# A change to a kernel

A Trainium2 kernel in raw Bass. Each change is traced through the code before it is run; then its result is given, and at the end why.

## The inputs

The reference program's inputs, by name, type and shape:

~~~text
L0_attn_x: float32 [1, 2048, 128]
L0_attn_wq: float32 [128, 128]
L0_attn_w_down: float32 [128, 64]
L0_attn_wk_up: float32 [64, 128]
L0_attn_wv_up: float32 [64, 128]
L0_attn_wo: float32 [128, 128]
L0_ffn_in_proj_w: float32 [384, 128]
L0_ffn_in_proj_b: float32 [384]
L0_ffn_out_proj_w: float32 [128, 128]
L0_ffn_out_proj_b: float32 [128]
L0_ffn_ln1_g: float32 [128]
L0_ffn_ln1_b: float32 [128]
L0_ffn_ln2_g: float32 [128]
L0_ffn_ln2_b: float32 [128]
L0_ffn_wg: float32 [128, 8]
L0_ffn_w1: float32 [8, 128, 512]
L0_ffn_b1: float32 [8, 512]
L0_ffn_w2: float32 [8, 512, 128]
L0_ffn_b2: float32 [8, 128]
~~~

## The kernel

This version passes the check below. Parts that the changes do not touch are left out, as marked.

~~~python
from contextlib import ExitStack
import numpy as np
import concourse.bass as bass
from concourse import mybir
from concourse.alu_op_type import AluOpType as ALU
ACT = mybir.ActivationFunctionType
AX = mybir.AxisListType.X
F32 = mybir.dt.float32
BF16 = mybir.dt.bfloat16
I32 = mybir.dt.int32
P = 128
D = 128
S = 2048
T = S // P
G = 4
GT = T // G
GW = GT * P
E = 8
FF = 512
FC = FF // P
CAP = S // E
H = 16
HD = D // H
NG = 4
GH = H // NG
PAGE = 32
PAGES = S // PAGE
EPS = 1e-5
SCALE = float(HD) ** -0.5
SAFE = 40.0
MASKED = -1e30
Q_PIECE = (2, 0, 0, 0, 1, 1)
K_PIECE = (0, 1, 0, 2, 0, 1)
HALF = P // 2
PAIRS = H // 2
SHIFT_ROW = len(Q_PIECE) * HD
MASK_ROW = SHIFT_ROW + 3
PER_TILE = P // PAGE
USED = MASK_ROW + GT * (PER_TILE - 1)
VW = HD + 1
VC = 32
assert USED <= HALF
def score_units(c):
    whole = [(0, 1), (2, 3)]
    units = []
    for j in range(GT * c):
        units.append([[[(h, j, GW * c, GW, 0)] for h in pair] for pair in whole])
    j, q = GT * c, GW * c
    units.append([[[(h, j, q, 4 * P, 0)] for h in pair] for pair in whole])
    units.append([[[(h, j + 1, q + P, 3 * P, 0), (h, j + 3, q + 3 * P, P, 3 * P)] for h in pair] for pair in whole])
    units.append([[[(h, j + 2, q + 2 * P, 2 * P, 0), (h + 2, j + 2, q + 2 * P, 2 * P, 2 * P)] for h in (0, 1)]])
    return units
BLOCKS = [(c, g) for c in range(G) for g in range(NG)]
GROUPS = [(k, group) for k, (c, _) in enumerate(BLOCKS) for group in score_units(c)]
UNITS = [(k, m, banks) for m, (k, group) in enumerate(GROUPS) for banks in group]
FIRST_UNIT = [min(n for n, unit in enumerate(UNITS) if unit[1] == m) for m in range(len(GROUPS))]
LAST_UNIT = [max(n for n, unit in enumerate(UNITS) if unit[1] == m) for m in range(len(GROUPS))]
LAST_GROUP = [max(m for m, group in enumerate(GROUPS) if group[0] == k) for k in range(len(BLOCKS))]
SLOTS = 3
PB = 8
OB = 2
LAG = 2
TE = GT * E
EARLY = G - 1
SLOT_AT = {1: (1, 3, 5), 2: (1, 3, 5, 9), 3: (1, 3, 6, 9, 12)}
SLOT_GROUPS = [min(m for m in range(len(GROUPS)) if GROUPS[m][0] == k) + at
               for k in range(NG, len(BLOCKS)) for at in SLOT_AT[BLOCKS[k][0]]]
EARLY_STEPS = [(step, i) for g in range(EARLY)
               for step, i in [(s, g) for s in "OAPCLRKB"] + [(s, t) for t in range(GT * g, GT * (g + 1)) for s in "HE"]]
assert len(SLOT_GROUPS) >= len(EARLY_STEPS)
EARLY_AT = list(zip(SLOT_GROUPS, EARLY_STEPS))
EARLY_BANK = {step: 7 - GROUPS[m][0] % OB for m, step in EARLY_AT}
EXP_AFTER = {LAST_UNIT[m] + SLOTS + 2: i for m, (step, i) in EARLY_AT if step == "L"}
ORDER = (
    {
        "pe": "A0 W0 A1 P0 P1 D0 C0 D1 D2 L0 A2 C1 P2 R0 A3 D3 P3 K0 D4 L1 D5 D6 D7 R1 H0 K1 C2 C3 B0 E0 E1 L2 "
              "E2 E3 B1 R2 E4 E5 K2 E6 E7 L3 B2 E8 E9 R3 E10 E11 K3 E12 E13 B3 E14 T0 E15 T1 T2 T3",
        "act": "A0 A1 M0 M1 C0 L0 A2 C1 A3 D0 K0 M2 L1 M3 D1 K1 C2 C3 B0 E0 E1 E2 L2 E3 B1 E4 E5 K2 V0 E6 E7 L3 "
               "B2 S0 E8 E9 E10 E11 K3 E12 V1 E13 B3 E14 T0 E15 V2 S1 T1 S2 T2 S3 T3",
        "dve": "X0 X1 W0 X2 P0 P1 X3 L0 R0 P2 K0 P3 L1 R1 D0 K1 H0 E0 E1 L2 E2 R2 E3 K2 Z0 E4 E5 F0 L3 E6 E7 R3 "
               "E8 E9 K3 Z1 E10 E11 E12 F1 E13 Z2 E14 E15 F2 Z3 F3",
        "pool": "X0 X1 X2 P0 P1 X3 D0 B0 B1 B2 B3 P2 P3 E0 E1 E2 E3 Z0 E4 E5 F0 E6 E7 E8 E9 Z1 E10 E11 E12 E13 Z2 "
                "F1 E14 E15 F2 Z3 F3",
    },
    {
        "pe": "O3 A3 P3 C3 L3 R3 K3 B3 E12 E13 E14 E15",
        "act": "A3 M3 C3 L3 K3 B3 E12 E13 E14 E15",
        "dve": "O3 X3 P3 L3 R3 K3 E12 E13 E14 E15 Z3 F3",
        "pool": "X3 P3 B3 E12 E13 E14 E15 Z3",
    },
)
def steps(n, engine):
    return [(word[0], int(word[1:])) for word in ORDER[n][engine].split()]
def build(nc, a, out):
    with ExitStack() as ctx:
        def sb(name, shape, dt=F32):
            return ctx.enter_context(nc.sbuf_tensor(name, shape, dt))
        def sem(name):
            return ctx.enter_context(nc.semaphore(name))
        ps = ctx.enter_context(nc.psum_tensor("ps", [P, 8, 512], F32))
        ident = sb("ident", [P, P])
        tri_bf = sb("tri_bf", [P, 2, P], BF16)
# ... lines 103 to 108 left out
        g1c = sb("g1c", [P, 2])
# ... lines 110 to 118 left out
        x_tm = sb("x_tm", [P, T, D])
        trio = sb("trio", [P, 3 * S])
        xT = trio[:, 0:S]
# ... lines 122 to 137 left out
        def rows(k):
            return arena[:, S * k:S * (k + 1)].rearrange("p (t d) -> p t d", d=D)
# ... lines 140 to 142 left out
        y1T = arena[:, 4 * S:5 * S], trio[:, S:2 * S]
# ... lines 144 to 183 left out
        piece_dram = nc.dram_tensor("piece_dram", [2, len(Q_PIECE), HD, 2, PAIRS, S], BF16).ap()
        shift_dram = nc.dram_tensor("shift_dram", [H, S], F32).ap()
        row_dram = nc.dram_tensor("row_dram", [H, S], BF16).ap()
        shift3_dram = nc.dram_tensor("shift3_dram", [3, H, S], BF16).ap()
# ... lines 188 to 194 left out
        ln_part, ln_stats, ln_var, ln_rstd, ln_offset, normed = ([sem(f"{n}_{kind}") for kind in ("rows", "ln1", "ln2", "attn")]
            for n in ("ln_part", "ln_stats", "ln_var", "ln_rstd", "ln_offset", "normed"))
        turned, copied = ([sem(f"{n}_{kind}") for kind in ("rows", "y1", "out", "attn")] for n in ("turned", "copied"))
        mha_mm, mha_read, logit_mm = sem("mha_mm"), sem("mha_read"), sem("logit_mm")
        max_ready, kept, high_mm, low_mm = (sem(n) for n in ("max_ready", "kept", "high_mm", "low_mm"))
        route, logit_sub, exp_ready, pick_ready, place_mm, coef_ready, coef_mm, coefT_ready = (sem(n) for n in
            ("route", "logit_sub", "exp_ready", "pick_ready", "place_mm", "coef_ready", "coef_mm", "coefT_ready"))
# ... lines 202 to 205 left out
        x_new = [sem(f"x_new_{after}") for after in ("ffn0", "attn", "ffn1")]
# ... lines 207 to 218 left out
        ROWS, LN1, LN2, ATTN = range(4)
        Y1, OUT = 1, 2
        CHAIN, BIAS, MISC = 4, 6, 7
        def cols(g):
            return slice(GW * g, GW * (g + 1))
        def bank_tiles(b):
            return ps[:, b, :].rearrange("p (t d) -> p t d", d=D)
        def rows_of(v, n=GT):
            return v.unsqueeze(1).to_broadcast([P, n, D])
        def group(g):
            return slice(GT * g, GT * (g + 1))
        def by_head(w):
            return w.rearrange("p (pair two d) -> p d two pair", two=2, d=HD)
        def by_half(w):
            return w.rearrange("p (d two pair) -> p d two pair", two=2, d=HD)
        def normed_groups(kind):
            return {ROWS: 0, LN2: G - 1}.get(kind, G)
        def base_rows(n, g):
            return base[n][:, GT * (g % 2):GT * (g % 2 + 1), :] if n else base[0][:, group(g), :]
        def base_tile(n, t):
            return base[n][:, t % (2 * GT) if n else t, :]
        SMALL, MHA, ROUTE, FOLD = 3, 6, 4, 2
        PACK_DMAS, SHIFT_DMAS = 4, 2
        STORE_DMAS = len(set(Q_PIECE))
        BOUNDS, BOUND_NORMS, BOUND_SHIFT = 7, 2, 5
        @block.sync
        def _(sp):
            def load_x(g):
                sp.dma_start(x_tm[:, group(g), :],
                             a["x"][cols(g), :].rearrange("(t p) d -> p t d", p=P)).then_inc(x_in[g], 16)
# ... lines 249 to 275 left out
            for side in range(2):
                for half in range(2):
                    src = a["template"][side].bitcast(BF16).unsqueeze(1).to_broadcast([USED - SHIFT_ROW, PAIRS, S])
                    sp.dma_start(packed[HALF * half + SHIFT_ROW:HALF * half + USED, side, :, :], src).then_inc(template_in, 16)
            def load_packed(from_pairs, pairs, where, done):
                for side in range(2):
                    for half in range(2):
                        src = piece_dram[side, :, :, half, from_pairs, where].rearrange("b d p n -> (b d) p n")
                        sp.dma_start(packed[HALF * half:HALF * half + SHIFT_ROW, side, pairs, where], src).then_inc(done, 16)
            def load_shift_row(g):
                sp.wait_ge(row_out, 16 * (g + 1))
                if g == 0:
                    sp.wait_ge(template_in, 16 * 2 * 2)
                for half in range(2):
                    at = HALF * half + SHIFT_ROW
                    sp.dma_start(packed[at:at + 1, 0, :, cols(g)],
                                 row_dram[PAIRS * half:PAIRS * (half + 1), cols(g)].unsqueeze(0)).then_inc(packed_in[g], 16)
            for g in range(G):
                for side, pieces in enumerate((Q_PIECE, K_PIECE)):
                    sp.wait_ge(low_piece, 2 * g + side + 1)
                    for k in range(3):
# ... lines 297 to 299 left out
                        src = piece[:, side, k, cols(g)].unsqueeze(1).to_broadcast([P, len(at), GW])
                        sp.dma_start(dst, src).then_inc(piece_out, 16)
                sp.wait_ge(piece_out, 16 * 2 * STORE_DMAS * (g + 1))
                load_packed(slice(0, PAIRS), slice(0, PAIRS), cols(g), packed_in[g])
                if g >= 1:
                    load_shift_row(g - 1)
                sp.wait_ge(bound, BOUNDS * g + BOUND_SHIFT)
                sp.dma_start(row_dram[:, cols(g)], shift_row[:, cols(g)]).then_inc(row_out, 16)
            load_shift_row(G - 1)
            sp.wait_ge(flag_ready, 1)
            beyond_safe = sp.value_load(flag[0:1, 0:1], min_val=0, max_val=H)
            with sp.If(beyond_safe > 0):
# ... lines 312 to 318 left out
                with sp.Fori(0, NG) as g:
# ... lines 320 to 322 left out
                    dst = shift_dram[bass.ds(g * GH, GH), :].rearrange("h (t p) -> (h t) p", p=P)
                    sp.dma_start(dst, topT[:, :]).then_inc(top_out, 16)
                sp.wait_ge(top_out, 16 + 16 * NG)
                for half in range(2):
# ... lines 327 to 339 left out
            for g in range(G):
                sp.wait_ge(x_new[2], g + 1)
                sp.dma_start(out[cols(g), :].rearrange("(t p) d -> p t d", p=P),
                             x_tm[:, GT * g:GT * (g + 1), :]).then_inc(stored, 16)
            sp.wait_ge(stored, 16 * G)
        @block.gpsimd
        def _(pool):
            def ln_rsqrt(kind, n, g):
                t, q, with_offset = group(g), G * n + g, g < normed_groups(kind)
                pool.wait_ge(ln_stats[kind], q + 1)
                pool.tensor_scalar(var_eps[:, t], mv[:, t, 1], EPS, None, ALU.add).then_inc(ln_var[kind], 1)
                if with_offset:
                    pool.tensor_scalar(neg_mean[:, t], mv[:, t, 0], -1.0, None, ALU.mult).then_inc(ln_offset[kind], 1)
                pool.wait_ge(ln_var[kind], q + 1)
                pool.tensor_tensor(rstd[:, t], var_eps[:, t], neg_half[:], ALU.pow).then_inc(ln_rstd[kind], 1)
                if with_offset:
                    pool.wait_ge(ln_rstd[kind], q + 1)
                    pool.wait_ge(ln_offset[kind], 2 * (normed_groups(kind) * n + g) + 1)
                    pool.tensor_tensor(offset[:, t], neg_mean[:, t], rstd[:, t], ALU.mult).then_inc(ln_offset[kind], 1)
            def add_bias(n, g):
                pool.wait_ge(x_new[1] if n else x_in[g], g + 1 if n else 16)
                pool.tensor_tensor(xb[n][:, group(g), :], x_tm[:, group(g), :], rows_of(lnb[:, 1, :]),
                                   ALU.add).then_inc(xb_ready, 1)
            def add_experts(n, t):
                k = T * n + t
# ... lines 365 to 368 left out
                pool.tensor_tensor(q, pair[n][:, t % 2, 0:2 * D], pair[n][:, t % 2, 2 * D:4 * D],
                                   ALU.add).then_inc(quad_ready, 1)
                pool.wait_ge(quad_ready, 2 * k + 1)
                pool.tensor_tensor(q[:, 0:D], q[:, 0:D], q[:, D:2 * D], ALU.add).then_inc(quad_ready, 1)
                pool.wait_ge(quad_ready, 2 * k + 2)
                if t % GT == 0:
                    pool.wait_ge(bias_read, G * n + t // GT + 1)
                pool.tensor_tensor(y[:, t, :], q[:, 0:D], base_tile(n, t), ALU.add).then_inc(z_ready, 1)
            def normalise(kind, n, g):
                pool.wait_ge(ln_offset[kind], 2 * (normed_groups(kind) * n + g) + 2)
                for t in range(GT * g, GT * (g + 1)):
                    ins = pool.tensor_scalar(y[:, t, :], y[:, t, :], rstd[:, t:t + 1], offset[:, t:t + 1], ALU.mult, ALU.add)
                ins.then_inc(normed[kind], 1)
            pool.memset(neg_half[:], -0.5).then_inc(prep_pool, 1)
            pool.wait_ge(prep_pool, 1)
            def feed_forward(n):
                for step, g in steps(n, "pool"):
                    if step == "X":
                        ln_rsqrt(ROWS, n, g)
                    elif step == "P":
                        ln_rsqrt(LN1, n, g)
                    elif step == "Z":
                        ln_rsqrt(LN2, n, g)
                    elif step == "F" and n == 0:
                        ln_rsqrt(ATTN, n, g)
                    elif step == "D":
                        pool.wait_ge(const_in, 16 * SMALL)
                        pool.tensor_scalar(lnb[:], lnb[:], 0.5, None, ALU.mult).then_inc(prep_pool, 1)
                        pool.wait_ge(prep_pool, 2)
                    elif step == "B":
                        add_bias(n, g)
                    elif step == "E":
                        add_experts(n, g)
            feed_forward(0)
            pool.memset(v_st[:, :, :, HD:VW], 1.0).then_inc(v_ones, 1)
            pool.wait_ge(piece_out, 16 * 2 * STORE_DMAS * G)
            for g in range(EARLY):
                ln_rsqrt(ROWS, 1, g)
                add_bias(1, g)
                ln_rsqrt(LN1, 1, g)
                normalise(LN1, 1, g)
                for t in range(GT * g, GT * (g + 1)):
                    add_experts(1, t)
                ln_rsqrt(LN2, 1, g)
                normalise(LN2, 1, g)
                pool.wait_ge(normed[LN2], EARLY + g + 1)
                pool.tensor_tensor(y[:, group(g), :], y[:, group(g), :], rows_of(lnb[:, 0, :]), ALU.mult).then_inc(z_part, 1)
                pool.wait_ge(z_part, G + g + 1)
                pool.wait_ge(xb_ready, G + g + 1)
                pool.tensor_tensor(x_tm[:, group(g), :], y[:, group(g), :], xb[1][:, group(g), :], ALU.add).then_inc(x_new[2], 1)
            feed_forward(1)
        @block.scalar
        def _(act):
            def normalise(kind, n, g, src, dst):
                act.wait_ge(ln_offset[kind], 2 * (normed_groups(kind) * n + g) + 2)
                for t in range(GT * g, GT * (g + 1)):
                    ins = nc.scalar.activation(dst[:, t, :], src[:, t, :], ACT.Identity,
                                               bias=offset[:, t:t + 1], scale=rstd[:, t:t + 1])
                ins.then_inc(normed[kind], 1)
            def copy_turned(kind, n, g, bank, dst):
                act.wait_ge(turned[kind], G * n + g + 1)
                nc.scalar.activation(dst[:, cols(g)], ps[:, bank, :], ACT.Copy).then_inc(copied[kind], 1)
            def gate_exp(n, g):
                act.wait_ge(logit_sub, G * n + g + 1)
                nc.scalar.activation(expo[n][:, group(g), :], logit[n][:, group(g), :], ACT.Exp).then_inc(exp_ready, 1)
            def feed_forward(n):
                for step, g in steps(n, "act"):
                    q, bank = G * n + g, CHAIN + g % 2
                    if step == "A":
                        copy_turned(ROWS, n, g, bank, xT)
                    elif step == "M":
                        normalise(LN1, n, g, y, y)
                    elif step == "C":
                        act.wait_ge(route_in, 16 * ROUTE)
                        act.wait_ge(turned[Y1], q + 1)
                        nc.scalar.activation(y1T[n][:, cols(g)], ps[:, bank, :], ACT.Identity,
                                             bias=g1c[:, 1:2], scale=g1c[:, 0:1]).then_inc(copied[Y1], 1)
                    elif step == "L":
                        gate_exp(n, g)
                    elif step == "D":
                        act.wait_ge(prep_mm, 4 + g)
                        nc.scalar.activation(w12[:, 512 * g:512 * (g + 1)], ps[:, g, :], ACT.Copy).then_inc(prep_act, 1)
                    elif step == "K":
                        act.wait_ge(coef_mm, q + 1)
                        nc.scalar.activation(coefT[:, g, :], ps[0:TE, MISC, P * (2 + g % 2):P * (3 + g % 2)],
                                             ACT.Copy).then_inc(coefT_ready, 1)
                    elif step == "B":
                        act.wait_ge(bias_mm, q + 1)
                        nc.scalar.activation(base_rows(n, g), bank_tiles(BIAS), ACT.Copy).then_inc(bias_read, 1)
                    elif step == "E":
                        t, k = g, T * n + g
                        act.wait_ge(high_mm, k + 1)
                        act.wait_ge(coef_ready, G * n + t // GT + 1)
                        if t >= 2:
                            act.wait_ge(pair_ready, k - 1)
                        for e in range(E // 2, E):
                            cut = slice(D * (e - E // 2), D * (e - E // 2 + 1))
                            ins = nc.scalar.activation(prod[n][:, t % 2, cut], ps[:, t % 2, cut], ACT.Copy,
                                                       scale=coef[n][:, t, e:e + 1])
                        ins.then_inc(high_ready, 1)
                    elif step == "V":
                        normalise(LN2, n, g, y, y)
                    elif step == "S":
                        normalise(ATTN, n, g, x_tm, xn)
                    elif step == "T":
                        copy_turned(ATTN, n, g, bank, xT)
            feed_forward(0)
            def take_values(g):
                act.wait_ge(v_mm, g + 1)
                nc.scalar.activation(v_st[:, group(g), :, 0:HD],
                                     ps[:, 4 * (g % 2) + 1, :].rearrange("p (t h d) -> p t h d", h=H, d=HD),
                                     ACT.Copy).then_inc(v_ready, 1)
            for w in range(2 * G + 1):
                if w < 2 * G:
                    act.wait_ge(rotated, w + 1)
                    nc.scalar.activation(piece[:, w % 2, 0, cols(w // 2)], rope[:, w % 2, 2, :],
                                         ACT.Copy).then_inc(high_piece, 1)
                    nc.scalar.activation(square[:, w, :], rope[:, w % 2, 2, :], ACT.Square).then_inc(squared, 1)
                if w >= 1:
                    act.wait_ge(rest_ready, w)
                    nc.scalar.activation(piece[:, (w - 1) % 2, 1, cols((w - 1) // 2)], rope[:, (w - 1) % 2, 3, :],
                                         ACT.Copy).then_inc(mid_piece, 1)
                if w >= 2 and w % 2 == 0:
                    take_values(w // 2 - 1)
            for n in range(len(UNITS)):
                act.wait_ge(score_mm, n + 1)
                if n >= PB:
                    act.wait_ge(pv_done, UNITS[n - PB][1] + 1)
                at = 2 * (n % SLOTS)
                nc.scalar.activation(pexp[:, n % PB, :], ps[:, at:at + 2, :].rearrange("p b n -> p (b n)"), ACT.Exp,
# ... lines 499 to 503 left out
        def _(dve):
            def ln_stats_of(kind, n, g, src):
                for t in range(GT * g, GT * (g + 1)):
                    ins = dve.bn_stats(stats[:, t, :], src[:, t, :])
                ins.then_inc(ln_part[kind], 1)
                dve.wait_ge(ln_part[kind], G * n + g + 1)
                for t in range(GT * g, GT * (g + 1)):
                    ins = dve.bn_aggr(mv[:, t, :], stats[:, t, :])
                ins.then_inc(ln_stats[kind], 1)
            def by_expert(bank, bank_cols, g):
                return ps[:, bank, bank_cols + TE * g:bank_cols + TE * (g + 1)].rearrange("p (t e) -> p t e", e=E)
            def over_experts(v, g):
                return v[:, group(g)].unsqueeze(2).to_broadcast([P, GT, E])
            def add_attention(g, bank):
                dve.wait_ge(out_mm, g + 1)
                dve.tensor_tensor(x_tm[:, group(g), :], x_tm[:, group(g), :], bank_tiles(bank), ALU.add).then_inc(x_new[1], 1)
            def row_stats(n, g):
                dve.wait_ge(x_new[1] if n else x_in[g], g + 1 if n else 16)
                ln_stats_of(ROWS, n, g, x_tm)
            def add_mha(n, g, bank):
                q = G * n + g
                dve.wait_ge(mha_mm, q + 1)
                dve.wait_ge(ln_rstd[ROWS], q + 1)
                if n == 0:
                    dve.wait_ge(prep_dve, 3)
                for t in range(GT * g, GT * (g + 1)):
                    ins = dve.scalar_tensor_tensor(y[:, t, :], ps[:, bank, D * (t % GT):D * (t % GT + 1)],
                                                   rstd[:, t:t + 1], b_mha[:], ALU.mult, ALU.add)
                ins.then_inc(mha_read, 1)
                dve.wait_ge(mha_read, q + 1)
                ln_stats_of(LN1, n, g, y)
            def sub_max(n, g, bank):
                q, tt = G * n + g, group(g)
                dve.wait_ge(logit_mm, q + 1)
                dve.tensor_reduce(row_max[:, tt], by_expert(bank, 0, g), AX, ALU.max).then_inc(max_ready, 1)
                dve.wait_ge(max_ready, q + 1)
                dve.tensor_tensor(logit[n][:, tt, :], by_expert(bank, 0, g), over_experts(row_max, g),
                                  ALU.subtract).then_inc(logit_sub, 1)
            def pick_expert(n, g):
                q, tt = G * n + g, group(g)
                if n == 0:
                    dve.wait_ge(route_in, 16 * ROUTE)
                dve.wait_ge(exp_ready, q + 1)
                dve.tensor_reduce(row_sum[:, tt], expo[n][:, tt, :], AX, ALU.add).then_inc(route, 1)
                dve.scalar_tensor_tensor(ranked[n][:, tt, :], expo[n][:, tt, :], 1.0, rank[:, tt, :],
                                         ALU.is_ge, ALU.mult).then_inc(route, 1)
                dve.wait_ge(route, 4 * q + 2)
                dve.tensor_reduce(row_pick[:, tt], ranked[n][:, tt, :], AX, ALU.max).then_inc(route, 1)
                dve.reciprocal(gate[:, tt], row_sum[:, tt]).then_inc(route, 1)
                dve.wait_ge(route, 4 * q + 4)
                dve.tensor_tensor(pick_bf[:, TE * g:TE * (g + 1)].rearrange("p (t e) -> p t e", e=E), ranked[n][:, tt, :],
                                  over_experts(row_pick, g), ALU.is_equal).then_inc(pick_ready, 1)
                dve.tensor_tensor(pick[:, tt, :], ranked[n][:, tt, :], over_experts(row_pick, g),
                                  ALU.is_equal).then_inc(pick_ready, 1)
            def keep_expert(n, g, bank):
                q, tt = G * n + g, group(g)
                dve.wait_ge(place_mm, q + 1)
                dve.wait_ge(pick_ready, 2 * q + 2)
                dve.scalar_tensor_tensor(pick[:, tt, :], by_expert(bank, P, g), float(CAP), pick[:, tt, :],
                                         ALU.is_le, ALU.mult).then_inc(kept, 1)
                dve.wait_ge(kept, q + 1)
                dve.tensor_tensor(coef[n][:, tt, :], pick[:, tt, :], over_experts(gate, g), ALU.mult).then_inc(coef_ready, 1)
                dve.wait_ge(coef_ready, q + 1)
            def low_experts(n, t, bank):
                k = T * n + t
                dve.wait_ge(low_mm, k + 1)
                dve.wait_ge(high_ready, k + 1)
                if t >= 2:
                    dve.wait_ge(quad_ready, 2 * (k - 2) + 1)
                for e in range(E // 2):
                    ins = dve.scalar_tensor_tensor(pair[n][:, t % 2, D * e:D * (e + 1)], ps[:, bank, D * e:D * (e + 1)],
                                                   coef[n][:, t, e:e + 1], prod[n][:, t % 2, D * e:D * (e + 1)],
                                                   ALU.mult, ALU.add)
                ins.then_inc(pair_ready, 1)
            def out_stats(n, g):
                dve.wait_ge(z_ready, T * n + GT * (g + 1))
                ln_stats_of(LN2, n, g, y)
            def feed_forward(n):
                for step, g in steps(n, "dve"):
# ... lines 583 to 603 left out
                    elif step == "D":
                        dve.wait_ge(fold_in, 16 * FOLD)
                        dve.wait_ge(prep_mm, 6)
                        dve.tensor_tensor(b12_cols, ps[:, 2, 0:E].unsqueeze(1).to_broadcast([P, GT, E]),
                                          b2_t.unsqueeze(1).to_broadcast([P, GT, E]), ALU.add).then_inc(prep_dve, 1)
                    elif step == "H":
                        dve.wait_ge(prep_mm, 7)
                        dve.wait_ge(const_in, 16 * SMALL)
                        dve.tensor_tensor(b12_big[:], ps[0:TE, 2, P:2 * P].unsqueeze(1).to_broadcast([TE, GT, D]),
                                          tile_is[:].unsqueeze(2).to_broadcast([TE, GT, D]), ALU.mult).then_inc(prep_dve, 1)
                        dve.wait_ge(prep_mm, 8)
                        dve.tensor_copy(by_half(wkv[:, 0, :]), by_head(ps[:, 3, 0:D]))
# ... lines 616 to 620 left out
                    elif step == "F":
                        if g < G - 1:
                            dve.wait_ge(normed[LN2], g + 1)
                            dve.tensor_tensor(y[:, tt, :], y[:, tt, :], rows_of(lnb[:, 0, :]), ALU.mult).then_inc(z_part, 1)
                            dve.wait_ge(z_part, q + 1)
                            dve.wait_ge(xb_ready, q + 1)
                            dve.tensor_tensor(x_tm[:, tt, :], y[:, tt, :], xb[n][:, tt, :], ALU.add).then_inc(x_new[0], 1)
                        else:
                            dve.wait_ge(ln_stats[LN2], q + 1)
# ... lines 630 to 636 left out
                            for t in range(GT * g, GT * (g + 1)):
                                ins = dve.scalar_tensor_tensor(x_tm[:, t, :], y[:, t, :], rstd[:, t:t + 1], xb[n][:, t, :],
                                                               ALU.mult, ALU.add)
                            ins.then_inc(x_new[2 * n], 1)
                        if n == 0:
                            dve.wait_ge(x_new[0], g + 1)
                            ln_stats_of(ATTN, n, g, x_tm)
            feed_forward(0)
# ... lines 645 to 647 left out
            for k, w in enumerate((wq[:], wkv[:, 0, :])):
                even_odd = w.rearrange("p (n two head) -> p n two head", two=2, head=H)
                to = wsw[:, k, :].rearrange("p (n two head) -> p n two head", two=2, head=H)
                dve.tensor_scalar(to[:, :, 0, :], even_odd[:, :, 1, :], -1.0, None, ALU.mult).then_inc(prep_dve, 1)
                dve.tensor_copy(to[:, :, 1, :], even_odd[:, :, 0, :]).then_inc(prep_dve, 1)
            dve.wait_ge(rope_in, 16 * 2)
            dve.memset(bound_k[:, 0:1], 0.0)
            dve.memset(worst[:, 0:1], 0.0)
            def bound_rows(g):
# ... lines 657 to 663 left out
                dve.wait_ge(bound, at + 3)
                dve.tensor_scalar(line[:, g:g + 1], bound_k[:, g + 1:g + 2], -0.51, None, ALU.mult).then_inc(bound, 1)
                dve.wait_ge(bound, at + 4)
                dve.tensor_scalar(shift_row[:, cols(g)], norms[0], -0.51, line[:, g:g + 1], ALU.mult, ALU.add).then_inc(bound, 1)
                dve.tensor_tensor(bound_qk[:, g:g + 1], longest[:, 0, g:g + 1], bound_k[:, g + 1:g + 2], ALU.add).then_inc(bound, 1)
                dve.wait_ge(bound, at + 6)
                dve.tensor_tensor(worst[:, g + 1:g + 2], worst[:, g:g + 1], bound_qk[:, g:g + 1], ALU.max).then_inc(bound, 1)
            for w in range(2 * G + 2):
                if w < 2 * G:
                    g, side = w // 2, w % 2
                    dve.wait_ge(proj_mm, w + 1)
                    for k, table in enumerate((cos, sin)):
                        dve.tensor_tensor(rope[:, w % 2, k, :], ps[:, 4 * (g % 2) + 2 * side + k, :],
                                          table[:, cols(g)], ALU.mult).then_inc(rope_part, 1)
                    dve.wait_ge(rope_part, 2 * w + 2)
                    if w >= 2:
                        dve.wait_ge(rest_ready, w - 1)
                        dve.wait_ge(squared, w - 1)
                    dve.tensor_tensor(rope[:, w % 2, 2, :], rope[:, w % 2, 0, :], rope[:, w % 2, 1, :],
                                      ALU.add).then_inc(rotated, 1)
                if 1 <= w <= 2 * G:
                    v = w - 1
# ... lines 686 to 690 left out
                if w >= 2:
                    v = w - 2
                    dve.wait_ge(mid_piece, v + 1)
                    dve.tensor_tensor(piece[:, v % 2, 2, cols(v // 2)], rope[:, v % 2, 3, :],
                                      piece[:, v % 2, 1, cols(v // 2)], ALU.subtract).then_inc(low_piece, 1)
                if w >= 3 and w % 2 == 1:
                    bound_rows((w - 3) // 2)
            dve.wait_ge(bound, BOUNDS * G)
            dve.tensor_scalar(beyond[:, 0:1], worst[:, G:G + 1], 2 * SAFE / SCALE, None, ALU.is_le).then_inc(bound, 1)
            dve.wait_ge(bound, BOUNDS * G + 1)
            dve.tensor_scalar(beyond[:, 1:2], beyond[:, 0:1], -1.0, 1.0, ALU.mult, ALU.add).then_inc(bound, 1)
            dve.wait_ge(beyond_mm, 1)
            dve.tensor_scalar(flag[:], ps[0:1, 0, 0:1], -2.0, None, ALU.mult).then_inc(flag_ready, 1)
            dve.wait_ge(flag_ready, 1)
            beyond_safe = dve.value_load(flag[0:1, 0:1], min_val=0, max_val=H)
            with dve.If(beyond_safe > 0):
                dve.memset(top[:, GH * T:P], 0.0).then_inc(max_read, 2)
                dve.sem_inc(top_ready, 1)
                with dve.Fori(0, NG) as gg:
                    for m in range(GH * T):
                        t = m % T
                        dve.wait_ge(max_mm, gg * (GH * T) + m + 1)
                        flat = ps[:, 4 * (m % 2):4 * (m % 2) + 4, :].rearrange("p b n -> p (b n)")
                        dve.tensor_reduce(top[:, m:m + 1], flat[:, 0:P * (t + 1)], AX, ALU.max).then_inc(max_read, 1)
                    dve.wait_ge(top_mm, gg + 2)
                    dve.wait_ge(top_out, gg * 16 + 16)
                    dve.tensor_scalar(topT[:], ps[0:GH * T, 0, 0:P], -1.0, None, ALU.mult).then_inc(top_ready, 1)
                dve.wait_ge(shift_in, 16 * 2)
                dve.tensor_copy(shift3[:, 0, :], shift).then_inc(true_shift, 1)
                dve.wait_ge(true_shift, 1)
                dve.tensor_tensor(shift_rest, shift, shift3[:, 0, :], ALU.subtract).then_inc(true_shift, 1)
                dve.wait_ge(true_shift, 2)
                dve.tensor_copy(shift3[:, 1, :], shift_rest).then_inc(true_shift, 1)
                dve.wait_ge(true_shift, 3)
                dve.tensor_tensor(shift3[:, 2, :], shift_rest, shift3[:, 1, :], ALU.subtract).then_inc(true_shift, 1)
                dve.wait_ge(true_shift, 4)
            dve.memset(ps[:, 6:8, :], 0.0).then_inc(o_clear, 1)
            def take_output(k):
                c, g = BLOCKS[k]
                dve.wait_ge(pv_done, LAST_GROUP[k] + 1)
                if k:
                    dve.wait_ge(o_read, k)
                dve.transpose(o_t[:].rearrange("p t v -> p (t v)"), ps[:, 6 + k % OB, :]).then_inc(o_turned, 1)
                dve.wait_ge(o_turned, k + 1)
                dve.reciprocal(den[:], o_t[:, :, HD]).then_inc(den_ready, 1)
                dve.wait_ge(den_ready, k + 1)
                if g == 0 and c:
                    dve.wait_ge(copied[OUT], c)
                dve.tensor_tensor(attn_n[:, :, HD * g:HD * (g + 1)], o_t[:, :, 0:HD],
                                  den[:].unsqueeze(2).to_broadcast([P, GW // VC, HD]), ALU.mult).then_inc(o_read, 1)
                if g == NG - 1:
                    dve.wait_ge(o_read, k + 1)
                    dve.transpose(oT[:, cols(c)], attn_n[:].rearrange("p t v -> p (t v)")).then_inc(copied[OUT], 1)
            def early(step, i):
                bank, q, k = EARLY_BANK[step, i], G + i, T + i
                if step == "O":
                    add_attention(i, bank)
                    row_stats(1, i)
                elif step == "A":
                    dve.wait_ge(turned[ROWS], q + 1)
                    dve.tensor_copy(xT[:, cols(i)], ps[:, bank, :]).then_inc(copied[ROWS], 1)
                elif step == "P":
                    add_mha(1, i, bank)
                elif step == "C":
                    dve.wait_ge(turned[Y1], q + 1)
                    dve.tensor_scalar(y1T[1][:, cols(i)], ps[:, bank, :], g1c[:, 0:1], g1c[:, 1:2],
                                      ALU.mult, ALU.add).then_inc(copied[Y1], 1)
                elif step == "L":
                    sub_max(1, i, bank)
                elif step == "R":
                    keep_expert(1, i, bank)
                elif step == "K":
                    dve.wait_ge(coef_mm, q + 1)
                    dve.tensor_copy(coefT[:, i, :], ps[0:TE, bank, P * (2 + i % 2):P * (3 + i % 2)]).then_inc(coefT_ready, 1)
                elif step == "B":
                    dve.wait_ge(bias_mm, q + 1)
                    dve.tensor_copy(base_rows(1, i), bank_tiles(bank)).then_inc(bias_read, 1)
                elif step == "H":
                    dve.wait_ge(high_mm, k + 1)
                    if i >= 2:
                        dve.wait_ge(pair_ready, k - 1)
                    for e in range(E // 2, E):
                        cut = slice(D * (e - E // 2), D * (e - E // 2 + 1))
                        ins = dve.tensor_scalar(prod[1][:, i % 2, cut], ps[:, bank, cut], coef[1][:, i, e:e + 1], None, ALU.mult)
                    ins.then_inc(high_ready, 1)
                elif step == "E":
                    low_experts(1, i, bank)
            dve.wait_ge(piece_out, 16 * 2 * STORE_DMAS * G)
            for m in range(len(GROUPS)):
                if m in LAST_GROUP:
                    take_output(LAST_GROUP.index(m))
                for at, (step, i) in EARLY_AT:
                    if at == m:
                        if step == "R":
                            pick_expert(1, i)
                        if step == "O" and i:
                            out_stats(1, i - 1)
                        early(step, i)
            out_stats(1, EARLY - 1)
            feed_forward(1)
        @block.tensor
        def _(pe):
            def by_tile(bank, g, lhs, rhs, done):
                for k in range(GT):
                    n = P * (GT * g + k)
                    ins = pe.matmul(ps[:, bank, D * k:D * (k + 1)], lhs[:, n:n + P], rhs, start=True, stop=True)
                ins.then_inc(done, 1)
            misc_read = {"L": logit_sub, "R": kept, "K": coefT_ready}
            misc_steps = [(step, G * n + g) for n in range(2) for step, g in steps(n, "pe") if step in misc_read]
            def misc_free(step, q):
                at = misc_steps.index((step, q))
                if at:
                    last, of = misc_steps[at - 1]
                    pe.wait_ge(misc_read[last], of + 1)
            def turn_rows(kind, g, src, bank):
                for k in range(GT):
                    ins = pe.transpose(ps[:, bank, P * k:P * (k + 1)], src[:, GT * g + k, :], ident[:])
                ins.then_inc(turned[kind], 1)
            def project_out(g, bank):
                pe.wait_ge(copied[OUT], g + 1)
                if g == 0:
                    pe.wait_ge(wo_in, 16 * GH)
                by_tile(bank, g, oT, wqo[:, 1, :], out_mm)
            def mha(n, g, bank):
                if n == 0:
                    pe.wait_ge(prep_dve, 4)
                pe.wait_ge(copied[ROWS], G * n + g + 1)
                by_tile(bank, g, xT, w_mha[:], mha_mm)
            def logits(n, g, bank):
                pe.wait_ge(copied[Y1], G * n + g + 1)
                if n == 0:
                    pe.wait_ge(route_in, 16 * ROUTE)
                for t in range(GT * g, GT * (g + 1)):
                    ins = pe.matmul(ps[:, bank, E * t:E * (t + 1)], y1T[n][:, P * t:P * (t + 1)], wg[:],
                                    start=True, stop=True)
                ins.then_inc(logit_mm, 1)
            def places(n, g, bank):
                pe.wait_ge(pick_ready, 2 * (G * n + g) + 1)
                first, end = GT * g, GT * (g + 1)
                pe.matmul(ps[:, bank, P + E * first:P + E * end], tri_bf[:, 0, :], pick_bf[:, E * first:E * end],
                          start=True, stop=False)
                for back in range(1, end):
                    at = max(first, back)
                    ins = pe.matmul(ps[:, bank, P + E * at:P + E * end], tri_bf[:, 1, :],
                                    pick_bf[:, E * (at - back):E * (end - back)], start=False, stop=(back == end - 1))
                ins.then_inc(place_mm, 1)
            def turn_coef(n, g, bank):
                pe.wait_ge(coef_ready, G * n + g + 1)
                pe.transpose(ps[0:TE, bank, P * (2 + g % 2):P * (3 + g % 2)],
                             coef[n][:, group(g), :].rearrange("p t e -> p (t e)"), ident[:]).then_inc(coef_mm, 1)
            def bias(n, g, bank):
                pe.wait_ge(coefT_ready, G * n + g + 1)
                pe.matmul(ps[:, bank, :], coefT[:, g, :], b12_big[:].rearrange("p t d -> p (t d)"), start=True, stop=False)
                for k in range(GT):
                    n0 = P * (GT * g + k)
                    ins = pe.matmul(ps[:, bank, D * k:D * (k + 1)], y1T[n][:, n0:n0 + P], ident[:],
                                    start=False, stop=(k == GT - 1))
                ins.then_inc(bias_mm, 1)
            def experts(n, t, high, bank):
                pe.matmul(ps[:, bank, :], y1T[n][:, P * t:P * (t + 1)], w12[:, 512 * high:512 * (high + 1)],
                          start=True, stop=True).then_inc(high_mm if high else low_mm, 1)
            def feed_forward(n):
                for step, g in steps(n, "pe"):
# ... lines 854 to 865 left out
                    elif step == "A":
                        if n == 0 and g >= 2:
                            pe.wait_ge(copied[Y1], g - 1)
                        pe.wait_ge(x_new[1] if n else x_in[g], g + 1 if n else 16)
                        if n == 0:
                            pe.wait_ge(mha_in, 16 * MHA)
# ... lines 872 to 874 left out
                    elif step == "C":
                        pe.wait_ge(normed[LN1], q + 1)
                        turn_rows(Y1, g, y, bank)
                    elif step == "L":
# ... lines 879 to 922 left out
                    elif step == "T":
                        if g >= 2:
                            pe.wait_ge(copied[ATTN], g - 1)
                        pe.wait_ge(normed[ATTN], g + 1)
                        turn_rows(ATTN, g, xn, bank)
            feed_forward(0)
            pe.wait_ge(prep_dve, PREP_DVE + 5)
            def project(g):
                pe.wait_ge(copied[ATTN], g + 1 if g == 0 else G)
                if g >= 2:
                    pe.wait_ge(bound, BOUNDS * (g - 2) + BOUND_SHIFT)
                    pe.wait_ge(v_ready, g - 1)
                    pe.wait_ge(rope_part, 4 * (g - 2) + 4)
                for side in range(2):
                    for k, lhs in enumerate(((wq[:], wsw[:, 0, :]), (wkv[:, 0, :], wsw[:, 1, :]))[side]):
                        ins = pe.matmul(ps[:, 4 * (g % 2) + 2 * side + k, :], lhs, xT[:, cols(g)], start=True, stop=True)
                    ins.then_inc(proj_mm, 1)
            def norms_and_values(g):
                for side in range(2):
                    pe.wait_ge(squared, 2 * g + side + 1)
                    pe.wait_ge(rope_part, 4 * g + 2 * side + 2)
                    pe.matmul(ps[0:H, 4 * (g % 2) + 2 * side, :], head_of[:], square[:, 2 * g + side, :],
                              start=True, stop=True).then_inc(norm_mm, 1)
                by_tile(4 * (g % 2) + 1, g, xT, wkv[:, 1, :], v_mm)
# ... lines 947 to 982 left out
                c, g = BLOCKS[k]
                if n == 0 or UNITS[n - 1][0] != k and g == 0:
                    pe.wait_ge(packed_in[c], 16 * (PACK_DMAS + SHIFT_DMAS))
                if n >= SLOTS:
                    pe.wait_ge(exp_done, n - SLOTS + 1)
                for i in range(len(banks[0])):
                    for b in range(2):
                        h, j, q, w, col = banks[b][i]
                        rows = slice(HALF * b, HALF * b + (USED if j >= GT * c else MASK_ROW))
                        pair = (GH * g + h) // 2
                        ins = pe.matmul(ps[:, 2 * (n % SLOTS) + b, col:col + w], packed[rows, 1, pair, P * j:P * (j + 1)],
                                        packed[rows, 0, pair, q:q + w], start=True, stop=True,
                                        tile_position=(HALF * b, 0))
                ins.then_inc(score_mm, 1)
            def values(m):
                k, group_units = GROUPS[m]
                c, g = BLOCKS[k]
                first = m == 0 or GROUPS[m - 1][0] != k
                pe.wait_ge(exp_done, LAST_UNIT[m] + 1)
                if first and k >= OB:
                    pe.wait_ge(o_turned, k - OB + 1)
                if first and k - 1 in LAST_EARLY:
                    early_read(*LAST_EARLY[k - 1])
                pieces = [(FIRST_UNIT[m] + u, b, block) for u, banks in enumerate(group_units)
                          for b in range(2) for block in banks[b]]
                for n, b, (h, j, q, w, col) in sorted(pieces, key=lambda x: (x[2][1], x[2][0])):
                    ins = pe.matmul(ps[32 * h:32 * h + VW, 6 + k % OB, q - GW * c:q - GW * c + w],
                                    v_st[:, j, GH * g + h, :], pexp[:, n % PB, 512 * b + col:512 * b + col + w],
                                    start=(j == 0), stop=(j == GT * c + 2), tile_position=(0, 32 * h), skip_group_check=True)
                ins.then_inc(pv_done, 1)
            LAST_EARLY = {GROUPS[m][0]: step for m, step in EARLY_AT}
            def early_read(step, i):
                done, count = {
                    "O": (x_new[1], i + 1), "A": (copied[ROWS], G + i + 1), "P": (mha_read, G + i + 1),
                    "C": (copied[Y1], G + i + 1), "L": (logit_sub, G + i + 1), "R": (kept, G + i + 1),
                    "K": (coefT_ready, G + i + 1), "B": (bias_read, G + i + 1), "H": (high_ready, T + i + 1),
                    "E": (pair_ready, T + i + 1)}[step]
                pe.wait_ge(done, count)
            def early(at, step, i):
                bank, k = EARLY_BANK[step, i], GROUPS[EARLY_AT[at][0]][0]
                if at and GROUPS[EARLY_AT[at - 1][0]][0] == k:
                    early_read(*EARLY_AT[at - 1][1])
                else:
                    pe.wait_ge(o_turned, k)
                if step == "O":
                    project_out(i, bank)
                elif step == "A":
                    pe.wait_ge(x_new[1], i + 1)
                    turn_rows(ROWS, i, x_tm, bank)
                elif step == "P":
                    mha(1, i, bank)
                elif step == "C":
                    pe.wait_ge(normed[LN1], G + i + 1)
                    turn_rows(Y1, i, y, bank)
                elif step == "L":
                    logits(1, i, bank)
                elif step == "R":
                    places(1, i, bank)
                elif step == "K":
                    turn_coef(1, i, bank)
                elif step == "B":
                    bias(1, i, bank)
                else:
                    experts(1, i, int(step == "H"), bank)
            pe.wait_ge(o_clear, 1)
            pe.wait_ge(v_ones, 1)
            done = 0
            for m in range(len(GROUPS)):
                while done < min(LAST_UNIT[m] + SLOTS, len(UNITS)):
                    scores(done)
                    done += 1
                values(m)
                for at, (where, (step, i)) in enumerate(EARLY_AT):
                    if where == m:
                        early(at, step, i)
            early_read(*EARLY_AT[-1][1])
            feed_forward(1)
PREP_MM, PREP_DVE = 8, 7
def bf16_bits(x):
    return (x.astype(np.float32).view(np.uint32) >> 16).astype(np.uint16)
def constants():
    inv = 1.0 / 10000.0 ** (np.arange(0, HD, 2, dtype=np.float32) / HD)
    ang = np.outer(np.arange(S, dtype=np.float32), inv)
    rope = np.stack([np.cos(ang), np.sin(ang)]).astype(np.float32)
    rope = np.repeat(rope.transpose(0, 2, 1), 2 * H, axis=1)
    te = np.arange(P)
    tile, page = np.arange(S) // P % GT, np.arange(S) % P // PAGE
# ... lines 1070 to 1077 left out
    return {
# ... lines 1079 to 1082 left out
        "rank": np.tile(E - np.arange(E, dtype=np.float32), T),
# ... lines 1084 to 1087 left out
def kernel(**inputs):
# ... lines 1089 to 1105 left out
    a = {k: nc.dram_tensor(f"in_{k}", x.shape, mybir.dt.from_np(x.dtype), kind="ExternalInput").ap()
         for k, x in arrays.items()}
    out = nc.dram_tensor("out_rows", (S, D), F32, kind="ExternalOutput").ap()
# ... lines 1109 to 1112 left out
~~~

## The check

Each version is built for the chip and then run in the instruction-level simulator with its race detector on. The run must end, and the outputs must be finite and agree with the reference within bounds. A version can fail by a data race, a semaphore race, a deadlock, NaN or inf, wrong values, a read of memory that it has not written, or a refusal by the build. The simulator fills memory that was never written with NaN and refuses most reads of bytes that still belong to an earlier tile.

## Change 1, to the kernel above

~~~diff
--- before.py
+++ after.py
@@ -62,11 +62,11 @@
 LAG = 2
 TE = GT * E
 EARLY = G - 1
-SLOT_AT = {1: (1, 3, 5), 2: (1, 3, 5, 9), 3: (1, 3, 6, 9, 12)}
+SLOT_AT = {1: (1, 4), 2: (1, 3, 5, 9), 3: (1, 4, 7, 9, 12)}
 SLOT_GROUPS = [min(m for m in range(len(GROUPS)) if GROUPS[m][0] == k) + at
                for k in range(NG, len(BLOCKS)) for at in SLOT_AT[BLOCKS[k][0]]]
 EARLY_STEPS = [(step, i) for g in range(EARLY)
-               for step, i in [(s, g) for s in "OAPCLRKB"] + [(s, t) for t in range(GT * g, GT * (g + 1)) for s in "HE"]]
+               for step, i in [(s, g) for s in "OPLRKB"] + [(s, t) for t in range(GT * g, GT * (g + 1)) for s in "HE"]]
 assert len(SLOT_GROUPS) >= len(EARLY_STEPS)
 EARLY_AT = list(zip(SLOT_GROUPS, EARLY_STEPS))
 EARLY_BANK = {step: 7 - GROUPS[m][0] % OB for m, step in EARLY_AT}
@@ -426,7 +426,7 @@
                                                bias=offset[:, t:t + 1], scale=rstd[:, t:t + 1])
                 ins.then_inc(normed[kind], 1)
             def copy_turned(kind, n, g, bank, dst):
-                act.wait_ge(turned[kind], G * n + g + 1)
+                act.wait_ge(turned[kind], G * n + (g + 1 - EARLY if n and kind == ROWS else g + 1))
                 nc.scalar.activation(dst[:, cols(g)], ps[:, bank, :], ACT.Copy).then_inc(copied[kind], 1)
             def gate_exp(n, g):
                 act.wait_ge(logit_sub, G * n + g + 1)
@@ -741,20 +741,20 @@
                 if g == NG - 1:
                     dve.wait_ge(o_read, k + 1)
                     dve.transpose(oT[:, cols(c)], attn_n[:].rearrange("p t v -> p (t v)")).then_inc(copied[OUT], 1)
+            def turn_rows(kind, g, src, dst):
+                for down in range(P // VC):
+                    for across in range(P // VC):
+                        to = dst[VC * across:VC * (across + 1), cols(g)].rearrange("p (t b r) -> p t b r", b=P // VC, r=VC)
+                        ins = dve.transpose(to[:, :, down, :], src[VC * down:VC * (down + 1), group(g), VC * across:VC * (across + 1)])
+                ins.then_inc(copied[kind] if kind == ROWS else turned[kind], 1)
             def early(step, i):
                 bank, q, k = EARLY_BANK[step, i], G + i, T + i
                 if step == "O":
                     add_attention(i, bank)
                     row_stats(1, i)
-                elif step == "A":
-                    dve.wait_ge(turned[ROWS], q + 1)
-                    dve.tensor_copy(xT[:, cols(i)], ps[:, bank, :]).then_inc(copied[ROWS], 1)
+                    turn_rows(ROWS, i, x_tm, xT)
                 elif step == "P":
                     add_mha(1, i, bank)
-                elif step == "C":
-                    dve.wait_ge(turned[Y1], q + 1)
-                    dve.tensor_scalar(y1T[1][:, cols(i)], ps[:, bank, :], g1c[:, 0:1], g1c[:, 1:2],
-                                      ALU.mult, ALU.add).then_inc(copied[Y1], 1)
                 elif step == "L":
                     sub_max(1, i, bank)
                 elif step == "R":
@@ -785,6 +785,12 @@
                             pick_expert(1, i)
                         if step == "O" and i:
                             out_stats(1, i - 1)
+                        if step == "L":
+                            dve.wait_ge(normed[LN1], G + i + 1)
+                            turn_rows(Y1, i, y, y1T[1])
+                            dve.wait_ge(turned[Y1], G + i + 1)
+                            dve.tensor_scalar(y1T[1][:, cols(i)], y1T[1][:, cols(i)], g1c[:, 0:1], g1c[:, 1:2],
+                                              ALU.mult, ALU.add).then_inc(copied[Y1], 1)
                         early(step, i)
             out_stats(1, EARLY - 1)
             feed_forward(1)
@@ -1013,8 +1019,8 @@
             LAST_EARLY = {GROUPS[m][0]: step for m, step in EARLY_AT}
             def early_read(step, i):
                 done, count = {
-                    "O": (x_new[1], i + 1), "A": (copied[ROWS], G + i + 1), "P": (mha_read, G + i + 1),
-                    "C": (copied[Y1], G + i + 1), "L": (logit_sub, G + i + 1), "R": (kept, G + i + 1),
+                    "O": (x_new[1], i + 1), "P": (mha_read, G + i + 1),
+                    "L": (logit_sub, G + i + 1), "R": (kept, G + i + 1),
                     "K": (coefT_ready, G + i + 1), "B": (bias_read, G + i + 1), "H": (high_ready, T + i + 1),
                     "E": (pair_ready, T + i + 1)}[step]
                 pe.wait_ge(done, count)
@@ -1026,14 +1032,8 @@
                     pe.wait_ge(o_turned, k)
                 if step == "O":
                     project_out(i, bank)
-                elif step == "A":
-                    pe.wait_ge(x_new[1], i + 1)
-                    turn_rows(ROWS, i, x_tm, bank)
                 elif step == "P":
                     mha(1, i, bank)
-                elif step == "C":
-                    pe.wait_ge(normed[LN1], G + i + 1)
-                    turn_rows(Y1, i, y, bank)
                 elif step == "L":
                     logits(1, i, bank)
                 elif step == "R":
~~~

### Trace

1. The diff, hunk by hunk.
   - `SLOT_AT` becomes `{1: (1, 4), 2: (1, 3, 5, 9), 3: (1, 4, 7, 9, 12)}`. `EARLY_STEPS` drops "A" and "C". `SLOT_GROUPS`, `EARLY_AT`, `EARLY_BANK` and `EXP_AFTER` follow.
   - `copy_turned` on ScalarE gets a new count on `turned[ROWS]` for n = 1.
   - VectorE gets its own `turn_rows`: 16 32x32-block transposes, SBUF to SBUF, raising `copied[ROWS]` or `turned[Y1]`. Step "O" calls it for `x_tm` to `xT`; branches A and C go.
   - The VectorE group loop does, at "L", a wait on `normed[LN1]`, the transposes of `y` into `y1T[1]`, a wait, and an in-place scale and bias that raises `copied[Y1]`.
   - On TensorE, `early_read` loses two keys and `early` loses its A and C branches.

2. Slot arithmetic. Blocks 4-7 give 4·2 = 8 slots, blocks 8-11 give 16, blocks 12-15 give 20: 44. `EARLY_STEPS` has 3·(6 + 8) = 42, so the assert holds. By index, group 0 has O0 and P0 at block 4 offsets 1 and 4, and L0 and R0 at block 5 offsets 1 and 4. Group 1 starts at index 14: O1 and P1 at block 9 offsets 5 and 9, L1 and R1 at block 10 offsets 1 and 3. Group 2 starts at index 28: O2 at block 12 offset 12, P2, L2, R2 at block 13 offsets 1, 4, 7. The last step, E of tile 11, is index 41 in block 15. A block has 4c + 3 groups (7, 11, 15), so every offset lies inside its block and before its last group.

3. Is attention output ready for each O? `project_out` waits for `copied[OUT]` at i + 1, raised by `take_output` of block 4i + 3. VectorE runs that for blocks 3, 7 and 11 at groups before O0 (block 4), O1 (block 9) and O2 (block 12). No cycle.

4. Does the L to R spacing deadlock? `pick_expert` waits for `exp_ready`, raised by `gate_exp`, keyed at unit `LAST_UNIT[mL] + SLOTS + 2`, that is +5; the consuming lines are left out. TensorE at R sits in `places` having issued scores up to `LAST_UNIT[mR] + 2`. ScalarE can reach its unit if `LAST_UNIT[mR] - LAST_UNIT[mL]` is at least 3. Each group but a block's last has two units. L0 to R0 is 3 groups, 6 units; L1 to R1 is 2 groups, 4 units; L2 to R2 is 3 groups, 6 units. ScalarE's own wait on `pv_done` there concerns unit +5 − 8 = −3, in a group before mL. The spacing suffices in all three.

5. Semaphore `turned[ROWS]`. In n = 0 TensorE raises it four times. The early phase no longer raises it. A3 in `feed_forward(1)` brings it to 5. ScalarE waits for 4·1 + (3 + 1 − 3) = 5. For n = 0 and for ATTN the count is g + 1, as before. Agreement.

6. Semaphore `copied[ROWS]`. ScalarE makes 1-4, VectorE 5, 6, 7 at O0-O2, ScalarE 8 at A3. `mha(1, i)` waits for 4 + i + 1 = 5, 6, 7. Can increments from two engines be confused? Increment 5 follows `out_mm`, which follows all first-pass TensorE work that consumed the first four; increment 8 follows TensorE's A3, issued after `mha` consumed 7. Each is ordered.

7. Semaphore `turned[Y1]`. TensorE makes 1-4, VectorE 5-7, TensorE C3 makes 8, and ScalarE's C3 waits for q + 1 = 8. VectorE waits on its own 5, 6, 7 before the in-place scale. `copied[Y1]` then reaches G + i + 1, which `logits` waits for. TensorE's C3 comes after it consumed `copied[Y1]` 7, so 8 cannot come early.

8. Transpose indexing. For `down` = 1, `across` = 2: source partitions 32-63, columns 64-95 of four tiles, shape [32, 4, 32]. Destination partitions 64-95, viewed as t, b, r with 4·4·32 = 512 columns, b = 1: also [32, 4, 32]. Element (token 32 + r, feature 64 + i) of tile t lands at row 64 + i, column 128t + 32 + r, which is the full transpose. First trip (0, 0) and last (3, 3) fill corner blocks likewise; 16 trips cover 128 x 512. The Trainium skill gives VectorE 32x32-block transposes to SBUF, so the composition from blocks is right. The stride on the middle dim is 128 with a run of 32. Whether the builder takes the three-dim operand is not printed; the older calls were flattened to two dims. The blocks are exact runs of 32, which leaves a small residual risk only.

9. Does starting source and destination in different quadrants hang? The skill's hang clause needs an instruction with two SBUF tensor inputs in different quadrants. A transpose has one input, so it is never the first party.

10. Reads of `x_tm` at O. `add_attention` raises `x_new[1]` and `row_stats` waits for g + 1 before `turn_rows`, so the same-engine read after write has a semaphore between. The next writer of these rows is the GpSimd add raising `x_new[2]`. It depends on experts, hence on `logits`, hence on `mha`, which waited for `copied[ROWS]`. VectorE is strict FIFO, so the last transpose's increment covers the fifteen before it. Ordered.

11. Write of `xT` at O rather than A. Earlier readers of `trio[:, 0:S]` include the first-pass `mha`, the projections and value matmuls on TensorE. `out_mm` comes from later matmuls, and matmuls complete in program order. The piece work that follows is bounded by `piece_out` before the loop. Other aliases of `trio` lie in left-out lines.

12. Read of `y` at L. VectorE waits for `normed[LN1]` at G + i + 1, raised by GpSimd's `normalise`, which needs `ln_stats[LN1]` from P, an earlier VectorE step. GpSimd reaches group i after finishing i − 1, which needs `out_stats(1, i - 1)`; VectorE runs that before `early("O", i)`. GpSimd's later write of `y` in `add_experts` depends on `pair_ready`, downstream of `copied[Y1]`.

13. In-place `tensor_scalar` on `y1T[1]`. Source and destination match element for element, so no port-order overlap arises; the scalars are `g1c` columns, whose load VectorE awaited at `route_in`. The preceding wait on `turned[Y1]` covers the read after write. Its reader, `logits`, waits for `copied[Y1]`.

14. PSUM banks. Steps in one block share bank `7 - k % OB`. P waits in `early_read("O")` when in the same block. O2 and P2 lie in different blocks; `LAST_EARLY[12]` is O2, and the first `values` of block 13 waits on it, while P2 waits for `o_turned` 13. The deleted keys A and C can no longer be looked up. The removed steps' own PSUM accesses go with their waits.

15. Weighing. No count disagrees, no cycle was found, and each moved access has an ordering line. The riskiest new access is the VectorE write of `y1T[1]` and its in-place rescale, closed by `dve.wait_ge(turned[Y1], G + i + 1)` and by `logits` waiting on `copied[Y1]`. What remains is acceptance of the three-dim transpose operand and unseen aliases of `trio`. The forecast is a pass.

Verdict before the run: it passes the check (chance of passing: 82 in 100).

### Result

The version passed the check. It also gave the right result on a Trainium2 chip.

## Why change 1 passed

A near version deadlocked:

~~~text
DeadlockException: Deadlock detected!
simulate(): machine quiescent with 37 timeline(s) still parked — deadlock:
  core 0 I-1831: parked on SemWait { wait: SyncWait { sync_type: semaphore, id: 152, ant_name: Some("turned_rows"), wait_mode: sem_ge_imm, wait_value: Some(8), wait_reg: None }, receive_overhead_ns: 8 }
  core 0 I-261: parked on SemWait { wait: SyncWait { sync_type: semaphore, id: 185, ant_name: Some("x_new_ffn1"), wait_mode: sem_ge_imm, wait_value: Some(4), wait_reg: None }, receive_overhead_ns: 0 }
[cut]
~~~

From that version to this one:

~~~diff
--- before.py
+++ after.py
@@ -427,5 +427,5 @@
                 ins.then_inc(normed[kind], 1)
             def copy_turned(kind, n, g, bank, dst):
-                act.wait_ge(turned[kind], G * n + g + 1)
+                act.wait_ge(turned[kind], G * n + (g + 1 - EARLY if n and kind == ROWS else g + 1))
                 nc.scalar.activation(dst[:, cols(g)], ps[:, bank, :], ACT.Copy).then_inc(copied[kind], 1)
             def gate_exp(n, g):
~~~

The easiest place to break is the count on `turned[ROWS]`. The change removes TensorE's three early "A" steps. VectorE's `turn_rows` stands in for them, but for ROWS it raises `copied[kind]`, not `turned[kind]`. So `turned[ROWS]` gets four increments in the first pass (the printed `ORDER` has A0 to A3) and one from A3 in `feed_forward(1)`: five in all.

The passing version waits for `G * n + (g + 1 - EARLY if n and kind == ROWS else g + 1)`, which for n = 1, g = 3 is 4 + 1 = 5. The near version kept `G * n + g + 1`, which is 8. Its message shows I-1831 parked on `turned_rows` at 8, a count that five increments never reach. In the printed code only ScalarE's A3 copy waits for that count; with it parked, `copied[ROWS]` never reaches 8, `mha` stops, and the store loop's last wait, `x_new_ffn1` at 4 (I-261), is never met.

`turned[Y1]` needs no such correction: VectorE raises it three times itself, so C3 makes 8. The deciding rule comes from the code: a wait's count must be one that the remaining increments reach. The message confirms it.

The trace in hindsight. The forecast was right. Step 5 decided it: 4 + 1 = 5 increments against a wait for 5, the very count the near version had wrong. Step 7 gives the matching 8 for `turned[Y1]`.

Step 4 rested on left-out lines that consume `EXP_AFTER`, step 11 on unseen aliases of `trio`, step 12 on `add_experts`, partly left out, and step 13 on the unprinted load of `g1c`. Step 8's doubt about the builder taking the three-dim transpose operands is settled: the kernel was built and ran. The pass shows no fault from the aliases in these runs, in the simulator and on the chip.

To carry over. When a change moves a step to another engine and that step no longer raises a semaphore, recount every later wait on that semaphore with the increments that remain, and treat separately each semaphore the new engine still raises.
